# A change to a kernel

A Trainium2 kernel in raw Bass. Each change is traced through the code before it is run; then its result is given, and at the end why.

## The inputs

From the reference program:

~~~python
kernel_name = 'mk_decoder_preln_d1_seqx_r4_0d1588'
~~~

The reference program's inputs, by name, type and shape:

~~~text
x: float32 [4, 512, 256]
ctx_1024: float32 [4, 512, 256]
fside_Bx1xSxS2_0: float32 [4, 1, 512, 512]
L0_attn_Wq: float32 [256, 256]
L0_attn_Wk: float32 [256, 256]
L0_attn_Wv: float32 [256, 256]
L0_attn_q_gamma: float32 [16]
L0_attn_q_beta: float32 [16]
L0_attn_k_gamma: float32 [16]
L0_attn_k_beta: float32 [16]
L0_attn_Wo: float32 [256, 256]
L0_attn_bo: float32 [256]
L0_xattn_Wq: float32 [1024, 256]
L0_xattn_Wk: float32 [1024, 256]
L0_xattn_Wv: float32 [1024, 256]
L0_xattn_Wo: float32 [256, 1024]
L0_ffn_gate_w: float32 [256, 8]
L0_ffn_gate_up_w: float32 [8, 256, 1024]
L0_ffn_down_w: float32 [8, 512, 256]
~~~

## The kernel

This version passes the check below. Parts that the changes do not touch are left out, as marked.

~~~python
import math
from contextlib import ExitStack
import concourse.bass as bass
from concourse import mybir
F32 = mybir.dt.float32
F32R = mybir.dt.float32r
U32 = mybir.dt.uint32
I32 = mybir.dt.int32
ALU = mybir.AluOpType
ACT = mybir.ActivationFunctionType
AX = mybir.AxisListType
P = 128
# ... lines 13 to 15 left out
TOP = 2
RSQRT_BITS = float(0x5F3759DF)
def build(nc, x, ctx_in, fside, wqkv, head_affine, rope, wo1, bo, wq2, wk2, wv2, wo2, gate_w, gate_up_w, down_w, out):
    B, S, D = x.shape
    H = 16
    HD = D // H
    E2 = wq2.shape[1]
    HD2 = E2 // H
    T = S // P
    KD = D // P
    SLOT = 32
    GH = P // SLOT
    G1 = H // GH
    GH2 = P // HD2
    G2 = H // GH2
    NE, _, F2 = gate_up_w.shape
    F = F2 // 2
    FT = F // P
    NT = B * T
    SCALE1 = 1.0 / math.sqrt(HD)
    x_v = x.rearrange("b (t p) d -> b p t d", p=P)
    c_v = ctx_in.rearrange("b (t p) d -> b p t d", p=P)
    m_v = fside.rearrange("b o (t p) k -> b p (o t) k", p=P)
# ... lines 39 to 45 stand in the diff
    ROWS = SPARE + SPARE_TILES * P
    assert T * TOP >= SPARE_TILES
    xs_dram = nc.dram_tensor("xs_dram", [ROWS, D], F32, kind="Internal").ap()
    ys_dram = nc.dram_tensor("ys_dram", [TILES * P, D], F32, kind="Internal").ap()
    with ExitStack() as ctx:
        def sb(name, shape, dt=F32):
            return ctx.enter_context(nc.sbuf_tensor(name, shape, dt))
        bank = ctx.enter_context(nc.psum_tensor("bank", [P, 8, 512], F32))
        share = sb("share", [P, NT, TOP])
        choice = sb("choice", [P, TOP, NT, NE])
        xs_row = sb("xs_row", [P, TOP, NT])
        next_row = sb("next_row", [P, NE])
        ident = sb("ident", [P, P])
        zeros = sb("zeros", [P, D])
        half_neg = sb("half_neg", [P, T])
        expert_no = sb("expert_no", [P, NE])
        ys_row = sb("ys_row", [P, TOP, NT], U32)
        region = sb("region", [P, NE])
        xn = sb("xn", [P, T, D])
        batch_slot = sb("batch_slot", [P, TOP, T], U32)
        scattered = ctx.enter_context(nc.semaphore("scattered"))
        def scatter(n):
            t, j = divmod(n, TOP)
            nc.gpsimd.indirect_dma_start(
                out=xs_dram, out_offset=bass.IndirectOffsetOnAxis(ap=batch_slot[:, j, t:t + 1], axis=0),
# ... lines 71 to 73 left out
        with ExitStack() as att:
# ... lines 75 to 87 left out
            causal = sa("causal", [P, S + P])
# ... lines 89 to 91 left out
            mb = sa("mb", [P, T, S])
            xT = sa("xT", [P, KD, S])
            cT = sa("cT", [P, KD, S])
            xTa = sa("xTa", [P, KD, S])
            with nc.sbuf_tensor("qkv", [P, T, 3 * D], F32) as qkv:
                pass
            kHL = sa("kHL", [P, 6 * S], F32R)
            kH = kHL[:, 0:2 * GH2 * S].rearrange("p (r i s) -> p r i s", r=2, i=GH2)
            kL = kHL[:, 2 * GH2 * S:].rearrange("p (r s) -> p r s", r=2)
# ... lines 101 to 103 left out
            o2T = sa("o2T", [P, G2, S])
            o1T = o2T[:, 0:G1, :]
            s_sb = sa("s_sb", [P, 3, S])
            p_sb = sa("p_sb", [P, 5, S])
            pH = sa("pH", [P, 2, T, S], F32R)
            pL = sa("pL", [P, 2, T, S], F32R)
# ... lines 110 to 116 left out
            ew = sa("ew", [P, T, TOP])
            esum = sa("esum", [P, T])
            chosen = sa("chosen", [P, TOP, T, NE])
            either = sa("either", [P, T, NE])
            rank = sa("rank", [P, T, NE])
            picked_row = sa("picked_row", [P, TOP, T, NE])
            slot_f = sa("slot_f", [P, TOP, T])
            before = sa("before", [P, P])
            ones = sa("ones", [P, P])
            with ExitStack() as shared:
# ... lines 127 to 129 left out
                qkT = sr("qkT", [P, 2, 3, S], F32R)
# ... lines 131 to 137 left out
            ROPE_SPACE = T * H * SLOT + 2 * 3 * S + T * GH * (3 * SLOT + 3 * 2 * HD + 3 * 2)
            loaded_later = att.enter_context(nc.semaphore("loaded_later"))
            with nc.semaphore("loaded") as loaded, nc.semaphore("pool_set") as pool_set, \
# ... lines 141 to 165 left out
                def _(pool):
                    pool.memset(ident[:], 0.0).then_inc(pool_set, 1)
                    pool.memset(causal[:], 0.0).then_inc(pool_set, 1)
                    pool.memset(half_neg[:], -0.5).then_inc(pool_set, 1)
                    pool.iota(expert_no[:], [[1, NE]], base=0, channel_multiplier=0,
                              allow_small_or_imprecise_dtypes=True).then_inc(pool_set, 1)
                    pool.iota(region[:], [[REGION, NE]], base=0, channel_multiplier=0,
                              allow_small_or_imprecise_dtypes=True).then_inc(pool_set, 1)
                    pool.memset(before[:], 1.0).then_inc(pool_set, 1)
                    pool.memset(ones[:], 1.0).then_inc(pool_set, 1)
                    pool.memset(zeros[:], 0.0).then_inc(pool_set, 1)
                    pool.iota(next_row[:], [[REGION, NE]], base=0, channel_multiplier=0,
                              allow_small_or_imprecise_dtypes=True).then_inc(pool_set, 1)
                    pool.wait_ge(pool_set, 9)
                    pool.affine_select(out=before[:], in_=before[:], compare_op=ALU.is_gt, fill=0.0, base=0,
                                       pattern=[[1, P]], channel_multiplier=-1).then_inc(pool_set, 1)
                    pool.affine_select(out=ident[:], in_=ident[:], compare_op=ALU.not_equal, fill=1.0, base=0,
                                       pattern=[[-1, P]], channel_multiplier=1).then_inc(pool_set, 1)
                    pool.affine_select(out=causal[:], in_=causal[:], compare_op=ALU.is_ge, fill=MASKED, base=S,
                                       pattern=[[-1, S + P]], channel_multiplier=1).then_inc(pool_set, 1)
                    pool.memset(xn[:], 0.0).then_inc(pool_set, 1)
                    for n in range(T * TOP):
                        pool.iota(batch_slot[:, n % TOP, n // TOP:n // TOP + 1], [[0, 1]], base=SPARE + n % SPARE_TILES * P,
                                  channel_multiplier=1).then_inc(pool_set, 1)
                    pool.wait_ge(pool_set, 13 + T * TOP)
                @block.vector
                def _(dve):
                    dve.wait_ge(loaded, 16 * LOADS)
                    HH = HD // 2
                    n = 0
                    for i in range(2 * GH):
                        a = i // GH
                        for (dst, src, rotated) in ((gcos, a, False), (gsin, a, True), (bsum, 2 + a, False),
                                                    (btmp, 2 + a, True)):
                            if not rotated:
                                nc.vector.tensor_tensor(dst[:, :, i, :], cs[:, :, 0, :],
                                                        affine[:, src:src + 1, :].to_broadcast([P, T, HD]),
                                                        ALU.mult).then_inc(tab, 1)
                                n += 1
                                continue
                            for half in range(2):
                                nc.vector.tensor_tensor(
# ... lines 208 to 327 left out
            with ExitStack() as stage:
# ... lines 329 to 332 left out
                xT0 = stage.enter_context(nc.sbuf_tensor("xT0", [P, KD, S], F32))
# ... lines 334 to 367 left out
                            mm = nc.tensor.matmul(bank[:, 2 + n % 6, 0:hi - lo], xT0[:, k, t * P:(t + 1) * P], w_qkv[:, k, lo:hi],
                                                  start=(k == 0), stop=(k == KD - 1))
                        mm.then_inc(produced, 1)
                    pe.wait_ge(evacuated, KD + 2 * T)
                    first_turn(pe, split_low, qk_turned)
                @block.scalar
                def _(act):
                    for k in range(KD):
                        act.wait_ge(produced, k + 1)
                        nc.scalar.copy(xT0[:, k, :], bank[:, k, :]).then_inc(evacuated, 1)
                    for n, (t, (lo, hi)) in enumerate(QKV_ORDER):
                        act.wait_ge(produced, KD + n + 1)
                        nc.scalar.copy(qkv[:, t, lo:hi], bank[:, 2 + n % 6, 0:hi - lo]).then_inc(evacuated, 1)
                    first_upper(act, rope_steps, split_high)
                    v_upper(act, evacuated, KD + 2 * T, v_high)
                    first_move(act, qk_turned, qk_moved)
# ... lines 384 to 392 stand in the diff
                return [(h, k * each + n) for n in range(each)] if 0 <= h < H and k < VALUE_STEPS else []
            def head_out(i, after):
                h, k = divmod(i - VALUES_LAG - VALUE_STEPS + 1 - after, T)
                return h if 0 <= h < H and k == 0 else None
            STEPS = U - T + VALUES_LAG + VALUE_STEPS
            class Soft:
                def __init__(self, sem, keys, mask, scale):
                    self.keys, self.mask, self.scale = keys, mask, scale
                    self.scored = sem("scored")
                    self.masked = sem("masked")
                    self.exped = sem("exped")
                    self.inverted = sem("inverted")
                    self.normed = sem("normed")
                    self.turned = sem("turned")
                    self.high = sem("high")
                    self.low = sem("low")
# ... lines 409 to 421 left out
                    nc.scalar.activation(p_sb[:, u % NPS, 0:n], s_sb[:, u % 3, 0:n], ACT.Exp, bias=negmax[:, u:u + 1],
                                         scale=-1.0, accum_out=psum_row[:, u:u + 1]).then_inc(self.exped, 1)
                def invert(self, dve, u):
                    dve.wait_ge(self.exped, u + 1)
                    nc.vector.reciprocal(psum_row[:, u:u + 1], psum_row[:, u:u + 1]).then_inc(self.inverted, 1)
                def norm(self, pool, u):
                    pool.wait_ge(self.inverted, u + 1)
                    n = self.keys(u)
                    nc.gpsimd.tensor_scalar(p_sb[:, u % NPS, 0:n], p_sb[:, u % NPS, 0:n], psum_row[:, u:u + 1], 1.0,
                                            ALU.mult, ALU.mult).then_inc(self.normed, 1)
                def turn(self, pe, u):
                    pe.wait_ge(self.normed, u + 1)
                    if u >= 3:
                        pe.wait_ge(self.low, u - 2)
                    for kt in range(self.keys(u) // P):
                        mm = nc.tensor.transpose(bank[:, T_BANK + u % 3, kt * P:(kt + 1) * P],
# ... lines 438 to 444 stand in the diff
                def move_high(self, act, u):
                    act.wait_ge(self.turned, u + 1)
                    if u >= 2 * T:
                        act.wait_ge(self.valued, (u // T - 1) * T)
                    dst, src = self.halves(u, pH)
                    nc.scalar.copy(dst, src).then_inc(self.high, 1)
                def move_low(self, dve, u):
                    dve.wait_ge(self.high, u + 1)
                    dst, src = self.halves(u, pL)
                    nc.vector.tensor_tensor(dst, src, f32(self.halves(u, pH)[0]), ALU.subtract).then_inc(self.low, 1)
                def values(self, pe, h, kt, stationary, rows, first_key_only):
                    if kt == 0:
                        pe.wait_ge(self.low, (h + 1) * T)
                    lo = kt * P if first_key_only else 0
                    for part in (pH, pL):
                        mm = nc.tensor.matmul(bank[0:rows, O_BANK + h % 2, lo:S], stationary, part[:, h % 2, kt, lo:S],
                                              start=(kt == 0 and part is pH), stop=(kt == T - 1 and part is pL))
                    mm.then_inc(self.valued, 1)
            def self_attention():
                with ExitStack() as stage:
                    def sem(name):
                        return stage.enter_context(nc.semaphore("s_" + name))
                    def ss(name, shape, dt=F32):
                        return stage.enter_context(nc.sbuf_tensor(name, shape, dt))
                    ss("rope_space_s", [P, ROPE_SPACE])
# ... lines 470 to 477 stand in the diff
                    last = k_is_twice
                    block = stage.enter_context(nc.Block())
                    UG = GH * T
                    ROPE_UP_TO = {0: "sum", 1: "center", 2: "squares", 3: "guess", 4: "times1", 5: "better2", 6: "scale",
                                  7: "sin1", 8: "cos", 9: "beta"}
                    SPLIT_AT, TURN_AT = 10, 12
                    BIAS_AT = 4
                    C_AT = {U - 16: 0, U - 12: 1}
                    K_AT = U - 8
                    SCATTER_AT = {g * UG + 4 * n + 2: g * 2 + n for g in range(G1) for n in range(2)}
                    @block.sync
                    def _(sp):
                        one = bass.ds(b, 1)
                        sp.dma_start(mb[:], m_v[one].rearrange("a p t d -> p (a t) d")).then_inc(m_in, 16)
                        sp.wait_ge(biased, T)
                        sp.dma_start(cb[:], c_v[one].rearrange("a p t d -> p (a t) d")).then_inc(c_in, 16)
# ... lines 494 to 499 left out
                    def _(dve):
                        done = 0
                        for i in range(U + LOW_LAG):
                            if i < U:
                                soft.mask_scores(dve, i)
                            if 1 <= i <= U:
                                soft.invert(dve, i - 1)
                            if i >= LOW_LAG:
                                soft.move_low(dve, i - LOW_LAG)
                            g, k = divmod(i, UG)
# ... lines 510 to 518 left out
                    def _(pool):
                        for i in range(U + 1):
                            if i >= 1:
                                soft.norm(pool, i - 1)
# ... lines 523 to 525 left out
                            g, k = divmod(i, UG)
# ... lines 527 to 534 left out
                    def _(act):
# ... lines 536 to 541 left out
                        def move_qk(g, a):
                            act.wait_ge(qk_turned, 3 * (g - 1) + a + 1)
                            if g >= 2:
                                act.wait_ge(soft.scored, UG * (g - 1))
                            nc.scalar.copy(qkT[:, g % 2, a, :], bank[:, J_BANK, :]).then_inc(qk_moved, 1)
                        def store(h):
                            g, i = divmod(h, GH)
                            act.wait_ge(soft.valued, T * (h + 1))
                            nc.scalar.copy(o1T[SLOT * i:SLOT * (i + 1), g, :], bank[0:SLOT, O_BANK + h % 2, :]).then_inc(stored, 1)
                        for i in range(STEPS + 1):
                            if i < U:
                                soft.exp(act, i)
                            g, k = divmod(i, UG)
# ... lines 555 to 559 left out
                            if HIGH_LAG <= i < U + HIGH_LAG:
                                soft.move_high(act, i - HIGH_LAG)
                            if i - 1 in C_AT:
                                k = C_AT[i - 1]
                                act.wait_ge(c_turned, k + 1)
                                nc.scalar.copy(cT[:, k, :], bank[:, J_BANK, :]).then_inc(c_moved, 1)
                            if i == K_AT + KD:
                                act.wait_ge(k_made, KD)
                                k_high(0, k_is_high)
                            if head_out(i, 1) is not None:
                                store(head_out(i, 1))
                    @block.tensor
                    def _(pe):
                        def turn_qk(g, a):
                            pe.wait_ge(split_low, 3 * (g - 1) + a + 1)
                            if g >= 2 or a:
# ... lines 576 to 582 stand in the diff
                            if u >= 2:
                                pe.wait_ge(soft.masked, u - 1)
                            part = slice(SLOT * i, SLOT * (i + 1))
                            n = max(soft.keys(u), 2 * P)
                            for k in (1, 2):
                                mm = nc.tensor.matmul(bank[:, S_BANK + u % 2, 0:n], qkT[part, g % 2, 0, t * P:(t + 1) * P],
                                                      qkT[part, g % 2, k, 0:n], start=(k == 1), stop=(k == 2))
                            mm.then_inc(soft.scored, 1)
                        for i in range(STEPS):
                            if i < U:
                                scores(i)
                            if TURN_LAG <= i < U + TURN_LAG:
                                soft.turn(pe, i - TURN_LAG)
                            for h, kt in values_at(i):
                                if kt == 0 and h >= 2:
                                    pe.wait_ge(stored, h - 1)
                                soft.values(pe, h, kt, v_pad[:, kt, h, :], SLOT, True)
                            g, k = divmod(i, UG)
# ... lines 601 to 613 left out
                nc.all_engine_barrier(sems_to_clear=range(first.num, last.num + 1))
# ... lines 615 to 639 left out
            def middle(v2s):
                with ExitStack() as stage:
# ... lines 642 to 647 left out
                    last = xna_ready
# ... lines 649 to 661 left out
                    def _(pe):
# ... lines 663 to 667 left out
                        for n in range(VJ):
                            t, half = divmod(n, 2)
# ... lines 670 to 680 left out
                    def v_half(n, side):
                        t, half = divmod(n, 2)
# ... lines 683 to 696 left out
                    def _(dve):
# ... lines 698 to 707 left out
                        dve.wait_ge(scattered, 16 * T * TOP * b + 16 * T * TOP)
# ... lines 709 to 711 left out
                        dve.wait_ge(xn_ready, T)
                        ln_stats(dve, xa, lambda t: dve.wait_ge(x_in, 16), steps_a)
                        v2_lower(4)
                        ln_apply(dve, xa, xna, root_a, xna_ready)
                        for n in range(5, VJ):
                            v2_lower(n)
                nc.all_engine_barrier(sems_to_clear=range(first.num, last.num + 1))
            def cross_attention(v2s):
                with ExitStack() as stage:
                    def sem(name):
                        return stage.enter_context(nc.semaphore("c_" + name))
                    def ss(name, shape, dt=F32):
                        return stage.enter_context(nc.sbuf_tensor(name, shape, dt))
                    qS = ss("qS", [P, 2, 2, S], F32R)
                    out_low = ss("out_low", [P // 2, S])
                    first = q_made = sem("q_made")
# ... lines 728 to 734 stand in the diff
                    UG = GH2 * T
                    K_AT, Q_AT = 0, UG // 2
                    K_END, Q_END = K_AT + KD - 1, Q_AT + KD - 1
                    QK_AT = {U: 0, U + 1: 1, STEPS - 1: 2, STEPS: 3}
                    QK_BANK = (J_BANK, S_BANK, S_BANK + 1)
                    @block.sync
                    def _(sp):
                        for j in range(1, G2):
                            sp.wait_ge(k_is_high, 2 * j)
                            k_twice(sp, j, k_is_twice[j % 2])
# ... lines 745 to 751 stand in the diff
                                if j:
                                    pe.wait_ge(k_is_low, 2 * j)
                                    pe.wait_ge(k_is_twice[j % 2], 32 * ((j + 1) // 2))
                            if u >= 2:
                                pe.wait_ge(soft.masked, u - 1)
                            mine = (LOWER, UPPER)[i]
                            dst = bank[:, S_BANK + u % 2, :]
                            q = qS[:, j % 2, i, t * P:(t + 1) * P]
                            nc.tensor.matmul(dst, q, kH[:, j % 2, i, :], start=True, stop=False)
                            nc.tensor.matmul(dst, q[mine], kL[mine, j % 2, :], start=False, stop=True).then_inc(soft.scored, 1)
                        project_pair(w_q2, xT, 0).then_inc(q_made, 1)
                        for i in range(STEPS + 1):
                            if i < U:
                                scores(i)
                            if TURN_LAG <= i < U + TURN_LAG:
                                soft.turn(pe, i - TURN_LAG)
                            j, k = divmod(i, UG)
# ... lines 769 to 780 left out
                            for h, kt in values_at(i):
                                if kt == 0 and h >= 2:
                                    pe.wait_ge(stored, h - 1)
                                soft.values(pe, h, kt, v2s[:, kt, h, :], P, False)
                            if i in QK_AT:
                                n = QK_AT[i]
                                if n in (1, 2):
                                    pe.wait_ge(soft.masked, U - 2 + n)
# ... lines 789 to 792 left out
                    def _(act):
                        def q_upper(j):
                            act.wait_ge(q_made, j + 1)
                            if j >= 2:
                                act.wait_ge(soft.scored, UG * (j - 1))
                            for i, part in enumerate((LOWER, UPPER)):
                                nc.scalar.copy(qS[part, j % 2, i, :], bank[part, J_BANK, :]).then_inc(q_high, 1)
                        def k_upper(j):
                            act.wait_ge(k_made, j)
                            if j >= 2:
                                act.wait_ge(soft.scored, UG * (j - 1))
                            k_high(j, k_is_high)
                        def lower_out(h):
                            act.wait_ge(soft.valued, T * (h + 1))
                            if h:
                                act.wait_ge(stored, h)
                            nc.scalar.copy(out_low[:], bank[UPPER, O_BANK + h % 2, :]).then_inc(low_out, 1)
                        q_upper(0)
                        for i in range(STEPS + 2):
                            if i < U:
                                soft.exp(act, i)
                            if HIGH_LAG <= i < U + HIGH_LAG:
                                soft.move_high(act, i - HIGH_LAG)
                            j, k = divmod(i, UG)
# ... lines 817 to 827 left out
                    def _(dve):
# ... lines 829 to 836 left out
                        def store(h):
                            dve.wait_ge(low_out, h + 1)
                            nc.vector.tensor_tensor(o2T[(LOWER, UPPER)[h % 2], h // 2, :], bank[LOWER, O_BANK + h % 2, :],
                                                    out_low[:], ALU.add).then_inc(stored, 1)
                        q_lower(0)
                        for i in range(STEPS + 2):
                            if i < U:
                                soft.mask_scores(dve, i)
                            if 1 <= i <= U:
                                soft.invert(dve, i - 1)
                            if LOW_LAG <= i < U + LOW_LAG:
                                soft.move_low(dve, i - LOW_LAG)
                            j, k = divmod(i, UG)
# ... lines 850 to 853 left out
                            if head_out(i, 2) is not None:
                                store(head_out(i, 2))
                    @block.gpsimd
                    def _(pool):
                        for u in range(U):
                            soft.norm(pool, u)
                nc.all_engine_barrier(sems_to_clear=range(first.num, last.num + 1))
            def route():
                with ExitStack() as stage:
# ... lines 863 to 873 left out
                    last = qk_moved
# ... lines 875 to 915 left out
                    def _(act):
# ... lines 917 to 926 left out
                        for t in range(T):
                            nc.scalar.activation(ew[:, t, :], top[:, t, 0:TOP], ACT.Exp, bias=ntop[:, t:t + 1], scale=1.0
                                                 ).then_inc(exped, 1)
                    @block.vector
                    def _(dve):
# ... lines 932 to 957 left out
                        step(*[nc.vector.tensor_tensor(chosen[:, j], expert_no[:, None, :].to_broadcast([P, T, NE]),
                                                       topf[:, :, j:j + 1].to_broadcast([P, T, NE]), ALU.is_equal)
                               for j in range(TOP)])
# ... lines 961 to 964 left out
                        nc.vector.tensor_tensor(share[:, bass.ds(b * T, T), :], ew[:], esum[:, :, None].to_broadcast([P, T, TOP]),
                                                ALU.mult)
                        for j in range(TOP):
# ... lines 968 to 974 left out
                        step(*[nc.vector.tensor_tensor(picked_row[:, j], chosen[:, j], rank[:], ALU.mult) for j in range(TOP)])
                        step(*[nc.vector.tensor_reduce(slot_f[:, j, :], picked_row[:, j], AX.X, ALU.add) for j in range(TOP)])
                        nc.vector.tensor_copy(batch_slot[:], slot_f[:]).then_inc(slotted, 1)
                        nc.vector.tensor_copy(xs_row[:, :, bass.ds(b * T, T)], slot_f[:])
                nc.all_engine_barrier(sems_to_clear=range(first.num, last.num + 1))
# ... lines 980 to 987 left out
        with ExitStack() as moe:
# ... lines 989 to 999 left out
            tile_no = sm("tile_no", [P, TILES])
            past = sm("past", [P, TILES, NE])
            skipped = sm("skipped", [P, TILES, NE])
            t_expert = sm("t_expert", [P, TILES])
            t_start = sm("t_start", [P, TILES])
            t_row = sm("t_row", [P, TILES])
            expert_of = sm("expert_of", [P, TILES], U32)
            row_of = sm("row_of", [P, TILES], U32)
            shift = sm("shift", [P, NE])
            shifted = sm("shifted", [P, NT, NE])
            ys_row_f = sm("ys_row_f", [P, TOP, NT])
# ... lines 1011 to 1017 left out
            with ExitStack() as sems:
# ... lines 1019 to 1025 left out
                stored = [sem("stored0"), sem("stored1")]
# ... lines 1027 to 1031 left out
                PAIRS = TILES // 2
                def raw(e):
                    return ((w_raw[:, e % 2], gate_up_w[e].rearrange("(k p) f -> p k f", p=P)),
                            (w_dn[:, e * FT:(e + 1) * FT], down_w[e].rearrange("(k p) f -> p k f", p=P)))
                def upper(engine, e):
                    return engine(w_guH[:, e * KD:(e + 1) * KD, :], w_raw[:, e % 2])
                def lower(engine, e):
                    return engine.tensor_tensor(w_guL[:, e * KD:(e + 1) * KD, :], w_raw[:, e % 2],
                                                f32(w_guH[:, e * KD:(e + 1) * KD, :]), ALU.subtract)
                @block.sync
                def _(sp):
                    for dst, src in raw(0):
                        sp.dma_start(dst, src).then_inc(w0_in, 16)
                    sp.wait_ge(pad_ready, 1)
                    for e in range(NE):
                        row = sp.value_load(pad_row[0:1, e:e + 1], min_val=0, max_val=SPARE - P)
                        sp.dma_start(xs_dram[bass.ds(row, P), :], zeros[:]).then_inc(padded, 16)
                    sp.wait_ge(padded, 16 * NE)
                    sp.wait_ge(scattered, 16 * T * TOP * (B + 1))
                    sp.wait_ge(map_ready, 1)
# ... lines 1052 to 1063 stand in the diff
                    load(1, 1)
                    for q in range(2):
                        sp.sem_inc(stored[q], 16)
                    load_next(0)
# ... lines 1068 to 1077 stand in the diff
                              allow_small_or_imprecise_dtypes=True).then_inc(no_set, 1)
                    for n in range(T * TOP):
                        scatter(n)
                    def fetch(e):
                        for dst, src in raw(e):
                            pool.dma_start(dst, src).then_inc(w_in[e % 2], 16)
                    pool.wait_ge(turned, 1)
                    fetch(1)
                    pool.wait_ge(w_ready, 1)
                    for e in range(1, NE):
                        if e + 1 < NE:
                            fetch(e + 1)
                        pool.wait_ge(w_in[e % 2], 16 * 2 * ((e + 1) // 2))
                        upper(nc.gpsimd.tensor_copy, e).then_inc(w_steps, 1)
                        pool.wait_ge(w_steps, 2 * e - 1)
                        lower(nc.gpsimd, e).then_inc(w_steps, 1)
# ... lines 1094 to 1096 left out
                def _(pe):
# ... lines 1098 to 1102 left out
                    def expert(i):
                        return pe.value_load(expert_of[0:1, bass.ds(i, 1)], min_val=0, max_val=NE - 1)
# ... lines 1105 to 1111 left out
                    def turn_hidden(i, q):
                        pe.wait_ge(hidden, i + 2)
                        for f in range(FT):
                            mm = nc.tensor.transpose(bank[:, HT_BANK, f * P:(f + 1) * P], hid[:, q, f * P:(f + 1) * P], ident[:])
                        mm.then_inc(h_turned, 1)
                    def down(i, q, e):
                        pe.wait_ge(hidT_ready, i + 1)
                        pe.wait_ge(ys_ready, i + 1)
                        for f in range(FT):
                            mm = nc.tensor.matmul(bank[:, DOWN_BANK + q, 0:D], hidT[:, q, f * P:(f + 1) * P],
                                                  w_dn[:, bass.ds(e * FT + f, 1), :].rearrange("p a d -> p (a d)"),
                                                  start=(f == 0), stop=(f == FT - 1))
                        mm.then_inc(downed, 1)
# ... lines 1125 to 1127 left out
                    e = expert(0)
                    pe.wait_ge(w_ready, e + 1)
                    widen(0, e, GATE_BANK, 0, gated)
                    turn(1, 1)
                    widen(0, e, UP_BANK, F, upped)
                    def tile_step(it, j, last=False):
                        i = 2 * it + j
                        q, r = j, 1 - j
                        e, e_next = expert(i), expert(i + 1)
                        pe.wait_ge(xs_low, i + 2)
                        pe.wait_ge(w_ready, e_next + 1)
                        widen(r, e_next, GATE_BANK, 0, gated)
                        turn_hidden(i, q)
                        if not last:
                            turn(it + 2, q)
                        widen(r, e_next, UP_BANK, F, upped)
                        down(i, q, e)
# ... lines 1145 to 1153 stand in the diff
                        act.wait_ge(turned, i + 1)
                        nc.scalar.copy(xsH[:, q, :], bank[:, XT_BANK, 0:KD * P]).then_inc(xs_high, 1)
                    def silu(i, q):
                        act.wait_ge(gated, i + 1)
                        act.wait_ge(hidden, i)
                        nc.scalar.activation(sil[:, q, :], bank[:, GATE_BANK + q, :], ACT.Silu).then_inc(silued, 1)
                    def move_y(it, j):
                        act.wait_ge(downed, 2 * it + j + 1)
                        act.wait_ge(stored[j], 16 * it + 16)
                        nc.scalar.copy(ys[:, j, :], bank[:, DOWN_BANK + j, 0:D]).then_inc(ys_ready, 1)
                    act.wait_ge(w0_in, 32)
                    upper(nc.scalar.copy, 0).then_inc(w0_high, 1)
                    act.sem_inc(ys_ready, 2)
                    move_x(0, 0)
                    act.wait_ge(gated, 1)
                    nc.scalar.activation(sil[:, 0, :], bank[:, GATE_BANK, :], ACT.Silu).then_inc(silued, 1)
                    move_x(1, 1)
                    with act.Fori(0, PAIRS - 1) as it:
                        for j in range(2):
# ... lines 1173 to 1181 stand in the diff
                    def step(ins):
                        nonlocal n
                        n += 1
                        ins.then_inc(map_steps, 1)
                        dve.wait_ge(map_steps, n)
                    nc.vector.tensor_copy(pad_row[:], next_row[:]).then_inc(pad_ready, 1)
                    step(nc.vector.tensor_tensor(used[:], next_row[:], region[:], ALU.subtract))
                    LOG_P = P.bit_length() - 1
                    step(nc.vector.tensor_scalar(tiles_f[:], used[:], float(P - 1), None, ALU.add))
                    step(nc.vector.tensor_copy(tiles_i[:], tiles_f[:]))
                    step(nc.vector.tensor_scalar(tiles_i[:], tiles_i[:], LOG_P, None, ALU.logical_shift_right))
                    step(nc.vector.tensor_copy(tiles_f[:], tiles_i[:]))
                    step(nc.vector.tensor_copy(ends[:], tiles_f[:]))
                    for e in range(1, NE):
                        step(nc.vector.tensor_tensor(ends[:, e:e + 1], ends[:, e:e + 1], ends[:, e - 1:e], ALU.add))
                    dve.wait_ge(no_set, 1)
                    shape = [P, TILES, NE]
# ... lines 1199 to 1211 left out
                    def multiply(i, q):
                        dve.wait_ge(silued, i + 1)
                        dve.wait_ge(upped, i + 1)
                        nc.vector.tensor_tensor(hid[:, q, :], bank[:, UP_BANK + q, :], sil[:, q, :], ALU.mult).then_inc(hidden, 1)
                    def move_hidden(i, q):
                        dve.wait_ge(h_turned, i + 1)
                        nc.vector.tensor_copy(hidT[:, q, :], bank[:, HT_BANK, :]).then_inc(hidT_ready, 1)
                    def x_lower(i, q):
                        dve.wait_ge(xs_high, i + 1)
                        nc.vector.tensor_tensor(xsL[:, q, :], bank[:, XT_BANK, 0:KD * P], f32(xsH[:, q, :]), ALU.subtract
                                                ).then_inc(xs_low, 1)
                    dve.wait_ge(w0_high, 1)
                    lower(nc.vector, 0).then_inc(w_ready, 1)
                    x_lower(0, 0)
                    x_lower(1, 1)
                    multiply(0, 0)
                    with dve.Fori(0, PAIRS - 1) as it:
                        for j in range(2):
# ... lines 1230 to 1238 stand in the diff
                    for j in range(TOP):
                        step(nc.vector.tensor_tensor(shifted[:], choice[:, j], shift[:, None, :].to_broadcast([P, NT, NE]), ALU.mult))
                        step(nc.vector.tensor_reduce(ys_row_f[:, j, :], shifted[:], AX.X, ALU.add))
                        step(nc.vector.tensor_tensor(ys_row_f[:, j, :], ys_row_f[:, j, :], xs_row[:, j, :], ALU.add))
                    nc.vector.tensor_copy(ys_row[:], ys_row_f[:])
            nc.all_engine_barrier()
        RING = 4
        with ExitStack() as sems:
            def sem(name):
                return sems.enter_context(nc.semaphore(name))
            x_all = sems.enter_context(nc.sbuf_tensor("x_all", [P, NT, D], F32))
            yg = sems.enter_context(nc.sbuf_tensor("yg", [P, RING, TOP, D], F32))
            x_in = [sem(f"x_in{b}") for b in range(B)]
            gathered = [sem(f"gathered{i}") for i in range(RING)]
            combined, out_done = sem("combined"), sem("out_done")
            block = sems.enter_context(nc.Block())
            @block.gpsimd
            def _(pool):
                for t in range(NT):
                    if t >= RING:
                        pool.wait_ge(combined, TOP * (t - RING + 1))
                    for j in range(TOP):
# ... lines 1261 to 1264 left out
            def _(dve):
                for t in range(NT):
                    if t % T == 0:
                        dve.wait_ge(x_in[t // T], 16)
                    dve.wait_ge(gathered[t % RING], 16 * TOP * (t // RING + 1))
                    for j in range(TOP):
                        if j:
                            dve.wait_ge(combined, TOP * t + j)
# ... lines 1273 to 1275 left out
            def _(sp):
                for b in range(B):
                    sp.dma_start(x_all[:, b * T:(b + 1) * T, :], out_v[:, b * T:(b + 1) * T, :]).then_inc(x_in[b], 16)
                for b in range(B):
                    sp.wait_ge(combined, TOP * T * (b + 1))
                    sp.dma_start(out_v[:, b * T:(b + 1) * T, :], x_all[:, b * T:(b + 1) * T, :]).then_inc(out_done, 16)
                sp.wait_ge(out_done, 16 * B)
def kernel(x, ctx_1024, fside_Bx1xSxS2_0, L0_attn_Wq, L0_attn_Wk, L0_attn_Wv, L0_attn_q_gamma, L0_attn_q_beta,
# ... lines 1284 to 1289 left out
    B, S, D = x.shape
    HD = D // 16
    as_np = lambda a: np.ascontiguousarray(np.asarray(a))
    theta = np.arange(S)[:, None] * np.exp(-np.arange(0, HD, 2) / HD * math.log(10000.0))[None, :]
# ... lines 1294 to 1313 left out
~~~

## The check

Each version is built for the chip and then run in the instruction-level simulator with its race detector on. The run must end, and the outputs must be finite and agree with the reference within bounds. A version can fail by a data race, a semaphore race, a deadlock, NaN or inf, wrong values, a read of memory that it has not written, or a refusal by the build. The simulator fills memory that was never written with NaN and refuses most reads of bytes that still belong to an earlier tile.

## Change 1, to the kernel above

~~~diff
--- before.py
+++ after.py
@@ -39,7 +39,7 @@
     out_b = out.rearrange("b (t p) d -> b p t d", p=P)
     out_v = out.rearrange("b (t p) d -> p (b t) d", p=P)
     TILES = (B * S * TOP + NE * (P - 1)) // P
-    TILES += TILES % 2
+    assert TILES % 2 == 1
     SPARE_TILES = TILES - B * S * TOP // P
     REGION = B * S + P
     SPARE = NE * REGION
@@ -384,9 +384,12 @@
             nc.all_engine_barrier(sems_to_clear=range(first.num, v_low.num + 1))
             TURN_LAG, HIGH_LAG, LOW_LAG, VALUES_LAG = 4, 3, 5, 10
             VALUE_STEPS = 2
+            TILE_ORDER = (0, 3, 1, 2)
             U = H * T
             S_BANK, T_BANK, O_BANK, J_BANK = 0, 2, 5, 7
             NPS = 5
+            def unit(u):
+                return u // T, TILE_ORDER[u % T]
             def values_at(i):
                 h, k = divmod(i - VALUES_LAG, T)
                 each = T // VALUE_STEPS
@@ -438,7 +441,7 @@
                                                  p_sb[:, u % NPS, kt * P:(kt + 1) * P], ident[:])
                     mm.then_inc(self.turned, 1)
                 def halves(self, u, dst):
-                    h, t = divmod(u, T)
+                    h, t = unit(u)
                     n = self.keys(u) // P
                     return (dst[:, h % 2, 0:n, t * P:(t + 1) * P],
                             bank[:, T_BANK + u % 3, 0:n * P].rearrange("p (k q) -> p k q", k=n))
@@ -470,8 +473,8 @@
                     first = c_in = sem("c_in")
                     m_in, rope_steps = sem("m_in"), sem("rope_steps")
                     split_high, split_low, qk_turned, qk_moved = sem("split_high"), sem("split_low"), sem("qk_turned"), sem("qk_moved")
-                    soft = Soft(sem, lambda u: (u % T + 1) * P,
-                                lambda u: causal[:, S - u % T * P:S - u % T * P + (u % T + 1) * P], SCALE1)
+                    soft = Soft(sem, lambda u: (unit(u)[1] + 1) * P,
+                                lambda u: causal[:, S - unit(u)[1] * P:S + P], SCALE1)
                     biased, stored = sem("biased"), sem("stored")
                     c_turned, c_moved, k_made = sem("c_turned"), sem("c_moved"), sem("k_made")
                     k_is_high, k_is_low, k_is_twice = sem("k_high"), sem("k_low"), sem("k_twice")
@@ -576,7 +579,7 @@
                                 pe.wait_ge(qk_moved, 3 * (g - 1) + a)
                             turn(J_BANK, tok_tiles(a)).then_inc(qk_turned, 1)
                         def scores(u):
-                            h, t = divmod(u, T)
+                            h, t = unit(u)
                             g, i = divmod(h, GH)
                             if u % UG == 0 and g:
                                 pe.wait_ge(qk_moved, 3 * g)
@@ -728,7 +731,7 @@
                     q_high, q_low, qkv_made, qkv_moved = sem("q_high"), sem("q_low"), sem("qkv_made"), sem("qkv_moved")
                     k_made, k_is_high, k_is_low = sem("k_made"), sem("k_high"), sem("k_low")
                     k_is_twice = [sem("k_twice0"), sem("k_twice1")]
-                    soft = Soft(sem, lambda u: S, lambda u: mb[:, u % T, :], 1.0)
+                    soft = Soft(sem, lambda u: S, lambda u: mb[:, unit(u)[1], :], 1.0)
                     low_out, stored = sem("low_out"), sem("stored")
                     last = stored
                     block = stage.enter_context(nc.Block())
@@ -745,7 +748,7 @@
                     @block.tensor
                     def _(pe):
                         def scores(u):
-                            h, t = divmod(u, T)
+                            h, t = unit(u)
                             j, i = divmod(h, GH2)
                             if u % UG == 0:
                                 pe.wait_ge(q_low, 2 * (j + 1))
@@ -1052,12 +1055,12 @@
                     def load(i, q):
                         row = sp.value_load(row_of[0:1, bass.ds(i, 1)], min_val=0, max_val=ROWS - P)
                         sp.dma_start(xs[:, q, :], xs_dram[bass.ds(row, P), :]).then_inc(loaded[q], 16)
-                    def load_next(it):
-                        for q in range(2):
+                    def load_next(it, more=True):
+                        for q in range(2 if more else 1):
                             sp.wait_ge(turned, 2 * it + q + 1)
                             load(2 * it + q + 2, q)
-                    def store(it):
-                        for q in range(2):
+                    def store(it, more=True):
+                        for q in range(2 if more else 1):
                             sp.wait_ge(ys_ready, 2 * it + q + 3)
                             sp.dma_start(ys_dram[bass.ds((2 * it + q) * P, P), :], ys[:, q, :]).then_inc(stored[q], 16)
                     load(0, 0)
@@ -1068,10 +1071,12 @@
                     with sp.Fori(1, PAIRS - 1) as it:
                         load_next(it)
                         store(it - 1)
+                    load_next(PAIRS - 1, more=False)
                     store(PAIRS - 2)
                     store(PAIRS - 1)
+                    store(PAIRS, more=False)
                     for q in range(2):
-                        sp.wait_ge(stored[q], 16 * (PAIRS + 1))
+                        sp.wait_ge(stored[q], 16 * (PAIRS + 2 - q))
                 @block.gpsimd
                 def _(pool):
                     pool.iota(tile_no[:], [[1, TILES]], base=0, channel_multiplier=0,
@@ -1145,9 +1150,10 @@
                     with pe.Fori(0, PAIRS - 1) as it:
                         tile_step(it, 0)
                         tile_step(it, 1)
-                    tile_step(PAIRS - 1, 0, last=True)
-                    turn_hidden(TILES - 1, 1)
-                    down(TILES - 1, 1, expert(TILES - 1))
+                    tile_step(PAIRS - 1, 0)
+                    tile_step(PAIRS - 1, 1, last=True)
+                    turn_hidden(TILES - 1, 0)
+                    down(TILES - 1, 0, expert(TILES - 1))
                 @block.scalar
                 def _(act):
                     def move_x(i, q):
@@ -1173,9 +1179,12 @@
                             silu(2 * it + j + 1, 1 - j)
                             move_x(2 * it + j + 2, j)
                             move_y(it, j)
-                    silu(TILES - 1, 1)
+                    silu(TILES - 2, 1)
+                    move_x(TILES - 1, 0)
                     move_y(PAIRS - 1, 0)
+                    silu(TILES - 1, 0)
                     move_y(PAIRS - 1, 1)
+                    move_y(PAIRS, 0)
                 @block.vector
                 def _(dve):
                     n = 0
@@ -1230,9 +1239,12 @@
                             move_hidden(2 * it + j, j)
                             x_lower(2 * it + j + 2, j)
                             multiply(2 * it + j + 1, 1 - j)
-                    move_hidden(TILES - 2, 0)
-                    multiply(TILES - 1, 1)
-                    move_hidden(TILES - 1, 1)
+                    move_hidden(TILES - 3, 0)
+                    x_lower(TILES - 1, 0)
+                    multiply(TILES - 2, 1)
+                    move_hidden(TILES - 2, 1)
+                    multiply(TILES - 1, 0)
+                    move_hidden(TILES - 1, 0)
                     step(nc.vector.tensor_tensor(shift[:], ends[:], tiles_f[:], ALU.subtract))
                     step(nc.vector.tensor_scalar(shift[:], shift[:], float(P), None, ALU.mult))
                     step(nc.vector.scalar_tensor_tensor(shift[:], expert_no[:], -float(REGION), shift[:], ALU.mult, ALU.add))
~~~

### Trace

1. The hunks, in order.
 - TILES: rounding to even becomes `assert TILES % 2 == 1`. This touches SPARE_TILES, ROWS, the DRAM sizes and the `[P, TILES]` tables.
 - `TILE_ORDER` and `unit(u)` are added.
 - `halves` takes t from `unit`, touching pH, pL and banks 2 to 4.
 - The self-attention keys and mask lambdas and `scores` use `unit`.
 - The cross-attention mask and `scores` use `unit`.
 - Sync: `load_next` and `store` gain `more`, a tail load and store are added, and the final `stored` waits change.
 - The PE, ACT and DVE tails handle an odd last tile in slot 0.

2. Shapes. A transpose of a whole row fills `bank[:, J_BANK, :]`, so S = 512 and T = 4. With GH = 4, H = 16, so U = 64. TILE_ORDER has four entries, each of 0..3 once. `unit(0..3)` gives (0,0), (0,3), (0,1), (0,2), and `unit(63)` gives (15,2). h is still u // T, so every head-based index keeps its value.

3. Mask slice. The old end was S - tP + (t+1)P = S + P, the same as the new text. For t = 3, start 128 and end 640 give 512 columns, equal to keys(u) = 512. `causal` is S + P = 640 wide. The slice closes inside the tile.

4. Do slots by u still agree when sizes jump 128, 512, 256, 384? `norm`, `exp` and `turn` use `self.keys(u)` with the same u. A p_sb slot is written over 0:n and read over 0:n. The scores matmul writes `max(keys, 2P)` columns, at least what is read. Its `masked` wait of u - 1 frees bank u % 2 of unit u - 2. `turn` waits `low` u - 2, so unit u - 3 has left T_BANK + u % 3. All counts go by u, not by t. Lines 409 to 421 are left out; the printed callbacks take u.

5. Does any consumer rely on ascending tiles inside a head? `values` waits `self.low, (h + 1) * T` at kt == 0, so all four units of the head have landed. It reads part[kt, lo:S], which is query tiles t >= kt, and each such t wrote 0:t+1 key tiles. Thus kt = 3 reads only tile 3, written by the head's second unit. Overwriting pH of head h waits `valued` (h-1)T, meaning heads through h-2 are done. The PSUM group opens with start at lo = 0 over the whole bank, so later matmuls add to set bits, as the Trainium skill's PSUM page states. No order dependence remains.

6. Are q and k present for tile 3 at u = 1? `scores` waits `qk_moved, 3 * g` at each group's first unit, and `move_qk` copies all S columns of each plane. Group 0 is prepared before this stage. Rewriting qkT slot g % 2 waits `scored` UG*(g-1), a group boundary. The cross stage takes q columns and mask row by the same t, and its sums are assembled per query column. Both closed.

7. Parity of TILES. (1024B + 127 NE) // 128 is 8B + NE - 1 for NE from 1 to 128, odd for even NE. With B = 2, NE = 8 as an example: TILES 23, PAIRS 11, SPARE_TILES 7; before, 24, 12 and 8.

8. Spare rows. The initial slots are `base=SPARE + n % SPARE_TILES * P` for n = 0..7. With seven spare tiles, n = 7 returns to the rows of n = 0. All seven tiles are still covered, so no unused tile reads unwritten DRAM. Do two scatters of the first round then write the same rows with no order? They sit at i = 2 and i = 54 in SCATTER_AT, and no printed Pool line waits on `scattered` between them. The Trainium skill's DMA page says the queue does not order completions. Both carry `xn` zeros, so the bytes are equal in either order. With NE = 8 the overlap is new; with NE = 4 the passing code (SPARE_TILES 4) already wraps twice over. The modulo and `assert T * TOP >= SPARE_TILES` allow for wrapping. Lines 71 to 73, 523 to 525 and 527 to 534 are left out, and whether the detector resolves indirect rows is not shown. It stays a residual risk of a data race.

9. Sync loads, with K = PAIRS = 11. Loads 0 and 1, then `load_next(0)` loads 2 and 3. The loop it = 1..9 loads through tile 21. `load_next(10, more=False)` waits `turned` 21 and loads tile 22 into slot 0. `turned` 21 means tile 20, that slot's last user, has been read. Slot 0 gets 12 loads and PE's `turn(K+1, 0)` is the twelfth.

10. Stores. The loop stores pairs 0..8, the tail 9, 10 and tile 22. `store(11)` waits `ys_ready` 25, and 2 + 23 moves = 25. stored[0] ends at 16 + 16*12 = 208 = 16*(11+2). stored[1] ends at 16 + 16*11 = 192 = 16*(11+1). `move_y(11, 0)` waits stored[0] 192, reached after pair 10's slot-0 store. ys_dram has 23*128 rows; the last starts at 22*128.

11. PE tail. The loop covers tiles 0..19. `tile_step(10,0)` is i = 20: it widens tile 21 into slot 1 after `xs_low` 22, turns hidden 20, turns tile 22, and does down 20. XT_BANK is free, because `xs_low` 22 means tile 21 has been lowered. `tile_step(10,1,last)` is i = 21: expert(22) is the last column, `xs_low` 23, then it widens tile 22 into slot 0. The final pair handles tile 22.

12. ACT and DVE tails. ACT ends its loop at silu 20, move_x 21, move_y 19. The tail gives silu 21, move_x 22, y 20, silu 22, y 21, y 22. DVE ends its loop at hidden 19, lower 21, multiply 20. The tail gives hidden 20, lower 22, multiply 21, hidden 21, multiply 22, hidden 22. Every tile occurs once, with slot i % 2.

13. Is `turn_hidden`'s wait of i + 2 reachable with 23 multiplies? For i = 22 it needs 24. The former tail needed 25 with 24 multiplies, so an unprinted initial increment of one exists. It also fits `silu`'s wait of `hidden` i as a two-slot release. Reachable.

14. Cyclic wait in the tail? PE at i = 20 needs lower 21, done in DVE's loop. Turning tile 22 needs the load, which needs `turned` 21 from PE step 18. That load precedes `store(9)`. Down 18 needs `ys_ready` 19, so y 16, which needs tile 14 stored: pair 7, already issued by sync. Down 20 precedes y 20, and DVE's lower 22 needs only move_x 22, which ACT runs before waiting on y 20. PE i = 21 then proceeds. Silu 22 needs gated 23 and `hidden` 22, both earlier. No cycle.

15. PSUM reuse for widen 22 in slot 0: `turn_hidden(20)` waited `hidden` 22, so multiply 20 is done with gate and up of slot 0. Down 22 waits `ys_ready` 23, so y 20 has left DOWN_BANK 0. Both are ordered.

16. Weighing: the permutation keeps head boundaries and the odd tail balances every count. The riskiest new accesses are the wrapped spare-row scatters of step 8, identical zeros under a wrap the code allows for. In the pipeline itself it is tile 22's load into slot 0, closed by `turned` 2K - 1. The forecast is a pass, with a data race as the main alternative.

Verdict before the run: it passes the check (chance of passing: 77 in 100).

### Result

The version failed with a data race.

~~~text
RaceCondition: Single-core race (core 0)
WRITE(xs_dram) without proper synchronization with prior op WRITE(xs_dram) that updates scattered to 16, but this WRITE only waited on scattered >= 0. Both are SDMA packets (numbered per (queue, engine) ring, over the whole run, in the order their producers registered them): prior is packet #0 on SWDGE queue 0 (qPoolDynamic) engine 0; current is packet #7 on SWDGE queue 0 (qPoolDynamic) engine 0: same ring (engine 0), but no packet from #0 up to (not including) #7 carries DMB or WB, and a bit on the later packet itself orders nothing before it. Remedy: DMB or WB on the earlier packet (or one b [cut]
Prior Instruction I-1002 :  PL DMACopy out=[dt.float32@xs_dram_set:[[256, 18304], [1, 256]]] in=[dt.float32@xn_set:[[1024, 128], [1, 256]], dt.uint32@batch_slot_set:[[8, 128], [1, 1]], R[Pool_last_index_1000]] queue=qPoolDynamic mode=Copy oob_is_err=True cce_op=AluOpType.bypass single_packet=False ant_dge_precooked=False  update:S[scattered]+=16
Current Instruction I-1149 :  PL DMACopy out=[dt.float32@xs_dram_set:[[256, 18304], [1, 256]]] in=[dt.float32@xn_set+768:[[1024, 128], [1, 256]], dt.uint32@batch_slot_set+7:[[8, 128], [1, 1]], R[Pool_last_index_1147]] queue=qPoolDynamic mode=Copy oob_is_err=True cce_op=AluOpType.bypass single_packet=False ant_dge_precooked=False  update:S[scattered]+=16
~~~

## Trying a fix

Step 8 found it: packets #0 and #7 are scatters n = 0 and n = 7 (`batch_slot_set+7`), on the same spare rows because the odd TILES leaves SPARE_TILES 7. Equal zeros excuse nothing. A repair must give all eight scatters their own rows; a wait would only serialize them.

~~~diff
--- before.py
+++ after.py
@@ -44,5 +44,5 @@
     REGION = B * S + P
     SPARE = NE * REGION
-    ROWS = SPARE + SPARE_TILES * P
+    ROWS = SPARE + T * TOP * P
     assert T * TOP >= SPARE_TILES
     xs_dram = nc.dram_tensor("xs_dram", [ROWS, D], F32, kind="Internal").ap()
@@ -186,5 +186,5 @@
                     pool.memset(xn[:], 0.0).then_inc(pool_set, 1)
                     for n in range(T * TOP):
-                        pool.iota(batch_slot[:, n % TOP, n // TOP:n // TOP + 1], [[0, 1]], base=SPARE + n % SPARE_TILES * P,
+                        pool.iota(batch_slot[:, n % TOP, n // TOP:n // TOP + 1], [[0, 1]], base=SPARE + n * P,
                                   channel_multiplier=1).then_inc(pool_set, 1)
                     pool.wait_ge(pool_set, 13 + T * TOP)
~~~

The eight initial scatters now write disjoint 128-row blocks from SPARE to ROWS, and the retained assert keeps every needed spare tile zeroed. The DRAM tensor grows by 128 rows, to 18432; no semaphore count changes. The left-out row map likely starts spare tiles at SPARE, and even one anchored at ROWS would stay within written rows. What remains is a fault in the odd pipeline tail that the early race hid; its counts balance. Chance of passing: 88 in 100.

The patched version passed the check.

The pass confirms that the shared rows were the fault. The patch cures it by removing the overlap; it adds no wait, keeps the whole change and gives up only 128 more DRAM rows. The row map in left-out lines was a guess, which the pass does not prove. "A repair must give all eight scatters their own rows" is too strong: a Pool wait before n = 7 for the full `scattered` count of all the scatters issued so far would also order the pair. The patched version was not run on a chip.

## Why change 1 failed

Within one ring, a later packet's write is ordered after an earlier packet's read, but not after its write; the Trainium skill's DMA page leaves such ordering to a wait on the completion semaphore. In the passing kernel the modulo by 8 was inert over n = 0..7, so no wait was needed. On a chip, not run, the printed code points to no harm from the overlap: both first-round scatters carry `pool.memset(xn[:], 0.0)` zeros, so either order leaves the same bytes.

The trace in hindsight. Step 8 had the pair and the missing wait, then downgraded them: "Both carry `xn` zeros, so the bytes are equal in either order." Equal bytes make the result harmless, but the check fails unordered writes to the same memory whatever they carry. Step 8 also said that "The modulo and `assert T * TOP >= SPARE_TILES` allow for wrapping", which treats intent as ordering. Step 16 carried this into the verdict.

NE need not have left doubt. The new assert makes NE even, and the old assert limits NE - 1 to 8, so SPARE_TILES is at most 7 against eight scatters: a wrap is certain. For even NE the old version had SPARE_TILES = NE, and any NE below 8 would have wrapped there too; its pass points to NE = 8.

The 18304 rows of `xs_dram` are 143 blocks of 128. NE(4B + 1) + NE - 1 = 143 then gives B = 4, where step 7's example took B = 2. TILES is 39 and PAIRS is 19, not 11. The slot and count arguments of steps 9 to 15 keep their form with 19, and the patched version's pass agrees with them.

To carry over. When a change shrinks a count used as a modulus for DMA destination rows, compare it with the number of DMAs in flight; two unordered writes to one row fail the race check even if both write zeros.
